# A change to a kernel

A Trainium2 kernel in raw Bass for eight cores. Each change is traced through the code before it is run; then its result is given, and at the end why.

## The inputs

From the reference program:

~~~python
kernel_name = 'mk_seq_postln_d1_jaxref_1024_66a343'
def setup_inputs(seed: int = 0):
    np.random.seed(seed)
    _w = jnp.asarray
    def _L0_attn_setup():
        import jax, jax.numpy as jnp
        import numpy as np
        B, N, D, H, BS = (4, 4096, 1024, 16, 64)
        key = jax.random.key(seed)
        ks = jax.random.split(key, 5)
        s = 0.02
        w = lambda k: jax.random.normal(k, (D, D), dtype=jnp.float32) * s
        return {'x': jax.random.normal(ks[0], (B, N, D), dtype=jnp.float32), 'Wq': w(ks[1]), 'bq': jnp.zeros((D,), jnp.float32), 'Wk': w(ks[2]), 'bk': jnp.zeros((D,), jnp.float32), 'Wv': w(ks[3]), 'bv': jnp.zeros((D,), jnp.float32), 'Wo': w(ks[4]), 'bo': jnp.zeros((D,), jnp.float32), 'global_indices': jnp.array([0, N // BS - 1], dtype=jnp.int32)}
    _L0_attn_in = _L0_attn_setup()
    def _L0_ffn_setup():
        import jax, jax.numpy as jnp
        import numpy as np
        B, S, D, H, E, K = (4, 2048, 1024, 4096, 4, 2)
        key = jax.random.key(seed)
        ks = jax.random.split(key, 7)
        s1 = 1.0 / np.sqrt(D)
        s2 = 1.0 / np.sqrt(H)
        return {'x': jax.random.normal(ks[0], (B, S, D), jnp.float32), 'w1': jax.random.uniform(ks[1], (E, D, H), jnp.float32, -s1, s1), 'b1': jax.random.uniform(ks[2], (E, H), jnp.float32, -s1, s1), 'w2': jax.random.uniform(ks[3], (E, H, D), jnp.float32, -s2, s2), 'b2': jax.random.uniform(ks[4], (E, D), jnp.float32, -s2, s2), 'wr': jax.random.uniform(ks[5], (D, E), jnp.float32, -s1, s1), 'br': jax.random.uniform(ks[6], (E,), jnp.float32, -s1, s1)}
    _L0_ffn_in = _L0_ffn_setup()
    _d = {
        "L0_attn_x": _L0_attn_in["x"],
        "L0_attn_Wq": _L0_attn_in["Wq"],
        "L0_attn_bq": _L0_attn_in["bq"],
        "L0_attn_Wk": _L0_attn_in["Wk"],
        "L0_attn_bk": _L0_attn_in["bk"],
        "L0_attn_Wv": _L0_attn_in["Wv"],
        "L0_attn_bv": _L0_attn_in["bv"],
        "L0_attn_Wo": _L0_attn_in["Wo"],
        "L0_attn_bo": _L0_attn_in["bo"],
        "L0_attn_global_indices": _L0_attn_in["global_indices"],
        "L0_ffn_w1": _L0_ffn_in["w1"],
        "L0_ffn_b1": _L0_ffn_in["b1"],
        "L0_ffn_w2": _L0_ffn_in["w2"],
        "L0_ffn_b2": _L0_ffn_in["b2"],
        "L0_ffn_wr": _L0_ffn_in["wr"],
        "L0_ffn_br": _L0_ffn_in["br"],
    }
    _x0 = _d["L0_attn_x"]
    _d["L0_attn_x"] = jax.random.normal(jax.random.fold_in(jax.random.key(seed), 1), (16, 2048, 1024), dtype=_x0.dtype)
    del _x0
    return _d
~~~

## The kernel

This version passes the check below. Parts that the changes do not touch are left out, as marked.

~~~python
from contextlib import ExitStack
import numpy as np
import concourse.bass as bass
import concourse.mybir as mybir
from concourse.bass_utils import run_bass_kernel_spmd
F32 = mybir.dt.float32
BF16 = mybir.dt.bfloat16
U32 = mybir.dt.uint32
AF = mybir.ActivationFunctionType
ALU = mybir.AluOpType
AX = mybir.AxisListType
N_CORES = 8
B_CORE = 2
SEQ = 2048
D = 1024
# ... lines 16 to 19 left out
E = 4
HID = 4096
TOK = B_CORE * SEQ
NPR = 8
NCH = SEQ // 128
NBLK = TOK // 128
TILE = 512
# ... lines 27 to 29 left out
NQ = [4 if o == "F" else 2 for o in ORDER]
QC = [sum(NQ[:j]) for j in range(NT + 1)]
# ... lines 32 to 45 stand in the diff
    "w1_ld0", "w1_ld1", "w1_ld2", "w1_ld3", "w1_ld4", "w1_ld5", "w1_ld6", "w1_ld7",
    "w2_ld0", "w2_ld1", "w2_ld2", "w2_ld3", "w2_ld4", "w2_ld5", "w2_ld6", "w2_ld7",
# ... lines 48 to 52 left out
def build_program(g_gather, g_keep):
    NK = len(g_keep)
    nc = bass.Bass("TRN2", target_bir_lowering=False)
    def hbm(name, shape, dt, kind="Internal"):
        return nc.dram_tensor(name, shape, dt, kind=kind).ap()
    IN = "ExternalInput"
    x_h = hbm("x", [TOK, D], F32, IN)
    xT_h = hbm("xT", [B_CORE, 4, 128, 8 * 512], F32, IN)
    wqk_h = hbm("wqk", [NPR, 128, 2 * D], F32, IN)
    wv_h = hbm("wv", [128, 8 * D], F32, IN)
    wo_h = hbm("wo", [128, 8 * D], F32, IN)
    bqk_h = hbm("bqk", [128, 16], F32, IN)
# ... lines 65 to 70 stand in the diff
    w2_h = hbm("w2", [8, E * 128, 4096], F32, IN)
    b2_h = hbm("b2", [E, D], F32, IN)
    y_h = hbm("y", [TOK, D], F32, "ExternalOutput")
    w1s = [hbm(f"w1s{k}", [E * 128, 4096], BF16) for k in range(8)]
    w2s = [hbm(f"w2s{k}", [E * 128, 4096], BF16) for k in range(8)]
    xs = hbm("xs", [TOK + TRASH, D], BF16)
    acc = [hbm(f"acc{i}", [TOK + TRASH, 512], F32) for i in range(2)]
    vt = hbm("vt", [VT * TILE, 2], U32)
    vt8 = vt.rearrange("(r q) w -> r (q w)", q=4)
    vt4 = vt.rearrange("(r q) w -> r (q w)", q=2)
    es = ExitStack()
    S = {n: es.enter_context(nc.semaphore(n)) for n in SEMS}
    def sb(es_, name, shape, dtype):
        return es_.enter_context(nc.sbuf_tensor(name, shape, dtype))
    def psum(name, shape, dtype):
        return es.enter_context(nc.psum_tensor(name, shape, dtype))
    ident = sb(es, "ident", [128, 128], BF16)
    ltri = sb(es, "ltri", [128, 128], BF16)
    ones_bf = sb(es, "ones_bf", [128, 128], BF16)
    ones32 = sb(es, "ones32", [128, 128], F32)
    epsc = sb(es, "epsc", [128, 1], F32)
    br_b = sb(es, "br_b", [128, E], F32)
    wts4 = sb(es, "wts4", [128, E], F32)
    ebase = sb(es, "ebase", [128, E], F32)
    k512 = sb(es, "k512", [128, 8], F32)
    iotu = sb(es, "iotu", [128, NT], F32)
    bse = sb(es, "bse", [128, 16], F32)
    iotp = sb(es, "iotp", [128, 1], F32)
# ... lines 99 to 104 stand in the diff
    mcar = sb(es, "mcar", [128, E], F32)
    mcar_bf = sb(es, "mcar_bf", [128, E], BF16)
    rtt = [sb(es, f"rtt{i}", [128, 8 * E], F32) for i in range(6)]
    rts = [sb(es, f"rts{i}", [128, 8], F32) for i in range(8)]
    vidx = sb(es, "vidx", [128, NT], U32)
    widx = sb(es, "widx", [128, NT], U32)
    dum = sb(es, "dum", [1, 1], F32)
    tab = sb(es, "tab", [128, 2 * QC[NT]], U32)
    es_a = ExitStack()
    wv = sb(es_a, "wv_sb", [128, 8 * D], BF16)
# ... lines 115 to 119 left out
    wo = sb(es_a, "wo_sb", [128, 8 * D], BF16)
    ctx = sb(es_a, "ctx", [128, NCH * D], BF16)
# ... lines 122 to 127 left out
    bq8 = sb(es_a, "bq8", [128, 8], F32)
# ... lines 129 to 133 left out
    ctxT = [sb(es_a, f"ctxT{i}", [128, D], BF16) for i in range(2)]
    xr = [sb(es_a, f"xr{i}", [128, D], F32) for i in range(3)]
    xb16 = [sb(es_a, f"xb16_{i}", [128, D], BF16) for i in range(2)]
    junk = sb(es_a, "junk", [128, D], BF16)
    with ExitStack() as e1:
        P = [sb(e1, f"P{i}", [128, 640], BF16) for i in range(3)]
        PT = [sb(e1, f"PT{i}", [128, 640], BF16) for i in range(2)]
# ... lines 141 to 149 stand in the diff
    bo_p = [ctx[:, 4 * D:5 * D], ctx[:, 5 * D:6 * D], ctx[:, 6 * D:7 * D]]
    junkF = junk.bitcast(F32)
    es_f = ExitStack()
# ... lines 153 to 173 left out
    psV = psum("psV", [128, 512], F32)
# ... lines 175 to 180 stand in the diff
        return [q2 for q2 in range(n2) if max(0, 2 * NQ[j] - 1 - n2 + q2) == at]
# ... lines 182 to 185 left out
    POS = {}
    nbank = [0, 0]
    def put(key, bank):
        POS[key] = (bank, nbank[bank])
# ... lines 190 to 243 left out
        return (0, 64) if keep[0] % 2 == 0 else (64, 128)
# ... lines 245 to 250 stand in the diff
        sp.dma_start(vt.rearrange("(t p q) w -> p t (q w)", p=128, q=4),
                     vinit.rearrange("p (t k) -> p t k", k=8)).then_inc(S["init_st"], 16)
        sp.dma_start(xs[TOK:TOK + TRASH, :].rearrange("(q p) d -> p q d", p=128),
                     zrow[:, :].unsqueeze(1).broadcast_to([128, 4, D])).then_inc(S["init_st"], 16)
        for i in range(2):
# ... lines 256 to 291 stand in the diff
                     b1_h.rearrange("(e p) k -> p e k", p=128)).then_inc(S["b1a_ld"], 16)
        for i in range(32):
            e, k = i // 8, i % 8
            if i:
                sp.wait_ge(S["csm"], 8 * i)
            if i == 0:
                sp.wait_ge(S["cast0"], 16 * 16)
# ... lines 299 to 316 left out
    def run_gpsimd(gp):
# ... lines 318 to 356 left out
        gp.affine_select(out=ident[:, :], in_=ident[:, :], compare_op=ALU.not_equal, fill=1.0,
                         base=0, pattern=[[-1, 128]], channel_multiplier=1)
        gp.affine_select(out=ltri[:, :], in_=ones_bf[:, :], compare_op=ALU.is_gt, fill=0.0,
                         base=0, pattern=[[1, 128]], channel_multiplier=-1).then_inc(S["const"], 1)
        jobs = [(w, s, k, e) for e in range(E) for k in range(8)
                for w, s in ((w1_h, w1s), (w2_h, w2s))]
        def cast(i):
            src, dst, k, e = jobs[i]
# ... lines 365 to 370 stand in the diff
                n = NPR * b + pr
# ... lines 372 to 374 left out
                if pr == NPR - 1 and b + 1 < B_CORE:
# ... lines 376 to 396 stand in the diff
        def load_rows(j):
# ... lines 398 to 405 left out
        def load_b1(j):
            if j:
                gp.wait_ge(S["h_act"], 32 * (j - 1) + 1)
            gp.indirect_dma_start(b1g[j % 2][:, :], None, b1_h,
                                  bass.IndirectOffsetOnAxis(ap=widx[:, j:j + 1], axis=0)).then_inc(S["b1_ld"], 16)
        def load_w(dst, srcs, sem, k, j):
            gp.indirect_dma_start(dst[:, 4096 * k:4096 * k + 4096], None, srcs[k],
                                  bass.IndirectOffsetOnAxis(ap=widx[:, j:j + 1], axis=0)).then_inc(S[f"{sem}{k}"], 16)
# ... lines 414 to 423 stand in the diff
        gp.wait_ge(S["vt_st"], 16 * 64)
# ... lines 425 to 463 left out
    def run_tensor(pe):
# ... lines 465 to 470 left out
        def kq_half(n, tt, which, half):
# ... lines 472 to 478 left out
            for dc in range(4 * half, 4 * half + 4):
                mm = pe.matmul(psP[bank][:, :], kq_col(n, which, dc),
                               xT[:, 4096 * tt + 512 * dc:4096 * tt + 512 * dc + 512], start=dc == 0, stop=dc == 7)
            if half:
                mm.then_inc(S[f"pp_ps{bank}"], 1)
        def kq_tile(n, tt, which):
            kq_half(n, tt, which, 0)
# ... lines 486 to 491 stand in the diff
                               wv[:, D * dc + 512 * half:D * dc + 512 * half + 512], start=dc == 0, stop=dc == 7)
            mm.then_inc(S[f"pp_ps{bank}"], 1)
        def scores(n, c):
            G = 16 * n + c
            if c == 0:
                bank, m = POS[("k", n, 3)]
                pe.wait_ge(S[f"pp_ev{bank}"], m + 1)
# ... lines 499 to 523 left out
        def turn(n, c):
            G = 16 * n + c
# ... lines 526 to 530 left out
            for u in range(2):
# ... lines 532 to 538 left out
                mm = pe.matmul(psT[:, o + 192:o + 320], p[:, 192:320], ident[:, :], start=True, stop=True,
                               is_transpose=True)
            mm.then_inc(S["t_ps"], 1)
        def values(n, c):
            G = 16 * n + c
            pe.wait_ge(S["pt_ev"], G + 1)
            if G:
                pe.wait_ge(S["nrm"], G)
            if c == 0:
# ... lines 548 to 553 stand in the diff
                o = 130 * u
                cl, ch = (c - 1) % NCH, (c + 1) % NCH
                pe.matmul(psV[:, o:o + 65], t[:, 0:128], vcol(c, h), start=u == 0, stop=False)
                pe.matmul(psV[64:128, o:o + 65], t[0:64, 128:192], vcol(ch, h)[0:64, :], start=False, stop=False)
                pe.matmul(psV[0:64, o:o + 65], t[64:128, 128:192], vcol(cl, h)[64:128, :], start=False, stop=False)
                mm = pe.matmul(psV[:, o + 65:o + 130], t[:, 192:320], vg[:, 65 * h:65 * h + 65], start=False,
                               stop=u == 1)
            mm.then_inc(S["pv_ps"], 1)
# ... lines 562 to 590 left out
        def ctx_turn(k):
# ... lines 592 to 600 left out
            for f in range(8):
                mm = pe.matmul(psT[:, 128 * f:128 * f + 128], ctx[:, D * c + 128 * f:D * c + 128 * f + 128],
                               ident[:, :], start=True, stop=True, is_transpose=True)
            mm.then_inc(S["ct_ps"], 1)
        def out_proj(k):
            c = k % NCH
            pe.wait_ge(S["ct_ev"], k + 1)
# ... lines 608 to 611 left out
            else:
# ... lines 613 to 618 stand in the diff
                    pe.matmul(psS[:, o:o + 512], ctxT[k % 2][:, 128 * dc:128 * dc + 128],
                              wo[:, D * dc + 512 * half:D * dc + 512 * half + 512], start=dc == 0, stop=False)
                pe.matmul(psS[:, o:o + 512], ones_bf[:, :], bo3[:, 512 * half:512 * half + 512], start=False,
                          stop=True).then_inc(S["o_ps"], 1)
        def ranks(g):
            pe.wait_ge(S["rt_m"], g + 1)
# ... lines 625 to 648 stand in the diff
            for n in range(NPR * b, NPR * b + NPR):
# ... lines 650 to 684 left out
            for c in range(NCH):
                k = NCH * b + c
                if b + 1 < B_CORE:
                    v_tile(b + 1, c, 0)
                    v_tile(b + 1, c, 1)
# ... lines 690 to 700 stand in the diff
            if QC[j] + q:
                pe.wait_ge(S["ft_ev"], QC[j] + q)
            else:
                pe.wait_ge(S["ct_ev"], NBLK)
            for dc in range(8):
                mm = pe.matmul(psT[:, 128 * dc:128 * dc + 128], xg[:, D * q + 128 * dc:D * q + 128 * dc + 128],
# ... lines 707 to 745 left out
        for half in range(2):
# ... lines 747 to 750 left out
    def run_scalar(ac):
        def q_evac(n, tt):
            bank, m = POS[("q", n, tt)]
            ac.wait_ge(S[f"pp_ps{bank}"], m + 1)
            if n == 0 and tt == 0:
                ac.wait_ge(S["bq8"], 1)
            ac.activation(qT[n % 2][:, 512 * tt:512 * tt + 512], psP[bank][:, :], AF.Identity,
                          bias=bq8[:, n % NPR:n % NPR + 1], scale=0.125).then_inc(S[f"pp_ev{bank}"], 1)
        def soft(n, c):
            G = 16 * n + c
# ... lines 761 to 768 stand in the diff
                              bias=nmx[G % 3][:, u:u + 1])
                a = ac.activation(P[G % 3][:, 320 * u + 192:320 * u + 320], psS[:, o + 192:o + 320], AF.Exp,
                                  bias=nmx[G % 3][:, 2 + u:3 + u])
            a.then_inc(S["exp"], 1)
        def turned(n, c):
            G = 16 * n + c
# ... lines 775 to 778 left out
        def row_soft(n, i, j):
            R = NK * n + i
# ... lines 781 to 794 left out
        for b in range(B_CORE):
# ... lines 796 to 814 left out
            def ctx_turned(k):
                ac.wait_ge(S["ct_ps"], k + 1)
                if k >= 2:
                    ac.wait_ge(S["o_ps"], 2 * (k - 1))
                ac.activation(ctxT[k % 2][:, :], psT[:, :], AF.Copy).then_inc(S["ct_ev"], 1)
            ctx_turned(NCH * b)
            for c in range(NCH):
# ... lines 822 to 846 stand in the diff
            w = 128 * NQ[j]
# ... lines 848 to 851 left out
            for hc in range(32):
# ... lines 853 to 856 left out
                ac.activation(hT[:, TILE * hc:TILE * hc + w], psS[:, 512 * (m % 4):512 * (m % 4) + w], AF.Gelu,
                              bias=b1g[j % 2][:, hc:hc + 1]).then_inc(S["h_act"], 1)
        for half in range(2):
# ... lines 860 to 871 left out
    def run_vector(v):
# ... lines 873 to 908 left out
        def maxes(n, c):
            G = 16 * n + c
# ... lines 911 to 913 left out
            s3 = psS[:, 1024 * (G % 2):1024 * (G % 2) + 1024].rearrange("p (u k) -> p u k", k=512)
            v.reduce_max(nmx[G % 3][:, 0:2], s3[:, :, 0:192], AX.X, negate=True)
            v.reduce_max(nmx[G % 3][:, 2:4], s3[:, :, 192:320], AX.X, negate=True).then_inc(S["mx"], 1)
# ... lines 917 to 924 stand in the diff
            v.reciprocal(rzt[:, :].unsqueeze(2), o4[:, :, 64:65]).then_inc(S["rz"], 1)
            v.wait_ge(S["rz"], G + 1)
            if G >= 2:
                v.wait_ge(S["ctx"], G - 1)
            v.tensor_tensor(ntmp[G % 2][:, :].rearrange("p (k w) -> p k w", w=64), o4[:, :, 0:64],
                            rzt[:, :].unsqueeze(2).broadcast_to([128, 4, 64]), ALU.mult).then_inc(S["nrm"], 1)
            v.wait_ge(S["nrm"], G + 1)
            parts = plain_parts(c)
# ... lines 933 to 942 left out
        def row_max(n, i, j):
            R = NK * n + i
# ... lines 945 to 955 left out
        def row_turned(n, i, half):
            R = NK * n + i
            bank, m = POS[("rt", n, i, half)]
            v.wait_ge(S[f"pp_ps{bank}"], m + 1)
            if R:
                before = (n, i - 1) if i else (n - 1, NK - 1)
                bank2, m2 = POS[("rv", *before)]
                v.wait_ge(S[f"pp_ps{bank2}"], m2 + 1)
            v.tensor_copy(PT_row[:, 1024 * half:1024 * half + 1024], psPb[bank][:, :]).then_inc(S[f"pp_ev{bank}"], 1)
        def row_normal(n, i):
            R, g = NK * n + i, g_keep[i]
            bank, m = POS[("rv", n, i)]
            v.wait_ge(S[f"pp_ps{bank}"], m + 1)
            v.reciprocal(rrzt[:, :], psP[bank][:, 64:65]).then_inc(S["rrz"], 1)
            v.wait_ge(S["rrz"], R + 1)
            for u in range(2):
                o = D * (g // 2) + 128 * (n % NPR) + 64 * u
# ... lines 973 to 1043 stand in the diff
        v.wait_ge(S["cst_ld"], 32)
        v.tensor_scalar(bq8[:, :], bqk[:, 0:8], 0.125, None, ALU.mult).then_inc(S["bq8"], 1)
        for tt in range(4):
            k_evac(0, tt)
# ... lines 1048 to 1053 stand in the diff
            rest = bo_r if i else bo_b
            v.tensor_copy(bo_p[i], rest).then_inc(S["bo_s"], 1)
            v.wait_ge(S["bo_s"], 2 * i + 1)
            v.tensor_copy(bo3[32 * i:32 * i + 1, :], bo_p[i][32 * i:32 * i + 1, :]).then_inc(S["bo3"], 1)
            v.tensor_tensor(bo_r, rest, bo_p[i], ALU.subtract).then_inc(S["bo_s"], 1)
            v.wait_ge(S["bo_s"], 2 * i + 2)
        for c in range(8, NCH):
# ... lines 1061 to 1066 stand in the diff
            for n in range(NPR * b, NPR * b + NPR):
                for c in range(NCH):
                    if c + 2 < NCH:
# ... lines 1070 to 1075 stand in the diff
                        if part[1] == 3:
                            g_copies(part[0])
                    if NK and c == 2:
# ... lines 1079 to 1096 left out
            if b + 1 < B_CORE:
                for tt in range(4):
                    k_evac(NPR, tt)
# ... lines 1100 to 1134 stand in the diff
        ne, ln, cum, dl = rts[0], rts[1], rts[2], rts[3]
        c48 = rtt[0][:, 0:32].rearrange("p (e k) -> p e k", k=8)
        step(v.tensor_copy(ne[:, 0:E], psV[:, 0:E]))
# ... lines 1138 to 1169 left out
        v.tensor_copy(vi3[:, :, 2:3], EJ[:, NFULL:NT].unsqueeze(2)).then_inc(S["idx"], 1)
# ... lines 1171 to 1175 left out
                          psT[:, :].rearrange("p (c t) -> p c t", t=128)).then_inc(S["ft_ev"], 1)
# ... lines 1177 to 1183 stand in the diff
        for q in range(NQ[0]):
# ... lines 1185 to 1257 left out
def kernel(L0_attn_x, L0_attn_Wq, L0_attn_bq, L0_attn_Wk, L0_attn_bk,
# ... lines 1259 to 1265 left out
    def f32(a):
        return np.ascontiguousarray(a, dtype=np.float32)
# ... lines 1268 to 1274 left out
    common = {
        "wqk": f32(wqk.transpose(3, 0, 1, 2, 4).reshape(NPR, 128, 2 * D)),
        "wv": by_part(L0_attn_Wv).reshape(128, 8 * D),
        "wo": by_part(L0_attn_Wo).reshape(128, 8 * D),
        "bqk": f32(np.concatenate([f32(L0_attn_bq).reshape(8, 128).T, f32(L0_attn_bk).reshape(8, 128).T], axis=1)),
# ... lines 1280 to 1285 stand in the diff
        "w2": f32(w2.reshape(8, E * 128, 4096)),
# ... lines 1287 to 1293 left out
        in_maps.append(dict(common, x=f32(shard.reshape(TOK, D)), xT=xT))
# ... lines 1295 to 1298 left out
~~~

## The check

Each version is built for the chip and then run in the instruction-level simulator with its race detector on. The run must end, and the outputs must be finite and agree with the reference within bounds. A version can fail by a data race, a semaphore race, a deadlock, NaN or inf, wrong values, a read of memory that it has not written, or a refusal by the build. The simulator fills memory that was never written with NaN and refuses most reads of bytes that still belong to an earlier tile. The race detector takes semaphore waits and drains, with what follows from them, as order. Queue order serves between TensorE's matmuls and transposes, except in the row-tile case below; on another engine it does not order a compute instruction's write after an earlier compute instruction's read, whatever the distance. It also counts as data races, when nothing orders them, two engines on one PSUM bank and 32-partition quadrant, reads included; two matmuls from different row tiles of one tiling mode into one bank and quadrant; and two Pool instructions in which different Q7 cores both read or both write the same 16 partitions, the cores being counted from each operand's start partition. A wait on an engine's compute instruction covers its earlier compute instructions. Most reads of SBUF or PSUM bytes last written under another tensor's name are refused, padding included.

## Change 1, to the kernel above

~~~diff
--- before.py
+++ after.py
@@ -32,14 +32,17 @@
 CS_HC = (1, 3, 4, 6, 7)
 CAP = TOK
 VT = 40
+GROUPS = ((0, 8), (8, 8), (16, 8), (24, 6), (30, 2))
+XLD = [(kind, NCH * b + c) for b in range(B_CORE) for kind in "wo" for c in range(NCH)]
+XIDX = {key: i for i, key in enumerate(XLD)}
 TRASH = 512
 SEMS = (
     "const", "vi", "cst_ld", "bo_ld", "bvb_ld", "wv_ld", "wo_ld", "wqk_ld0", "wqk_ld1",
-    "xt_ld0", "xt_ld1", "xt_ld2", "xt_ld3", "bq8", "init_st", "wrb_ld",
+    "xt_ld0", "xt_ld1", "xt_ld2", "xt_ld3", "bq8", "init_st", "wrb_ld", "rp_ld", "won_ld", "sm3", "wo_ps", "wow", "xws", "lg_ps", "lg_rd",
     "pp_ps0", "pp_ps1", "pp_ev0", "pp_ev1", "vg_cp", "g_cp", "gq_cp",
     "s_ps", "mx", "exp", "t_ps", "pt_ev", "pv_ps", "rz", "nrm", "ctx",
     "rmx", "rrz",
-    "ct_ps", "ct_ev", "o_ps", "r_add", "bst", "agg", "lnv", "rstd", "nmr", "x1", "lgt",
+    "ct_ps", "ct_ev", "o_ps", "r_add", "bst", "agg", "lnv", "rstd", "nmr", "x1",
     "xr_ld0", "xr_ld1", "xr_ld2", "bo_s", "bo3", "cvt", "acc_st0", "acc_st1", "acc_st2", "xs_st0", "xs_st1",
     "rt", "rt_m", "rt_d", "rt_e", "rk_ps", "rt_i", "mc", "vt_st", "cn_ps", "idx", "cz",
     "cast0", "castr",
@@ -65,6 +68,9 @@
     bv_h = hbm("bv", [D], F32, IN)
     bo_h = hbm("bo", [D], F32, IN)
     wr_h = hbm("wr", [E * D], F32, IN)
+    wrp_h = hbm("wrp", [128, 8 * E], F32, IN)
+    won_h = hbm("won", [128, 8 * D], F32, IN)
+    bop_h = hbm("bop", [128, 8], F32, IN)
     br_h = hbm("br", [E], F32, IN)
     w1_h = hbm("w1", [8, E * 128, 4096], F32, IN)
     b1_h = hbm("b1", [E * 128, 32], F32, IN)
@@ -99,6 +105,10 @@
     stat = [sb(es, f"stat{i}", [128, 12], F32) for i in range(2)]
     mv = [sb(es, f"mv{i}", [128, 4], F32) for i in range(2)]
     lgr = sb(es, "lgr", [128, NBLK * E], F32)
+    xw = sb(es, "xw", [128, NBLK * E], F32)
+    mva = sb(es, "mva", [128, NBLK * 4], F32)
+    wow = sb(es, "wow", [128, 8 * 3 * E], BF16)
+    wb = sb(es, "wb", [128, 2 * E], F32)
     dd = sb(es, "dd", [128, NBLK * 4], U32)
     slot = sb(es, "slot", [128, NBLK * 2], U32)
     msel = sb(es, "msel", [128, 8 * E], BF16)
@@ -141,9 +151,16 @@
         P_row = sb(e1, "P_row", [128, SEQ], BF16)
         PT_row = sb(e1, "PT_row", [128, SEQ], BF16)
         ntmp = [sb(e1, f"ntmp{i}", [128, 256], F32) for i in range(2)]
-    with ExitStack() as e2:
-        wr_b = sb(e2, "wr_b", [128, E * D], F32)
     es_a.close()
+    wr_b = wv.bitcast(F32)
+    won = ctx[:, 8 * D:16 * D]
+    wrp = ctx.bitcast(F32)[:, 3584:3584 + 32]
+    bop = ctx.bitcast(F32)[:, 3616:3624]
+    sm = ctx.bitcast(F32)[:, 3624:3664]
+    smr = ctx.bitcast(F32)[:, 3664:3704]
+    sm3 = ctx[:, 7424:7544]
+    wof = ctx.bitcast(F32)[:, 3800:3832]
+    wor = ctx.bitcast(F32)[:, 3840:3872]
     vinit = junk.bitcast(U32)[:, 0:VT * 8]
     zrow = xb16[0]
     bo_b, bo_r = ctx.bitcast(F32)[:, 0:D], ctx.bitcast(F32)[:, D:2 * D]
@@ -175,6 +192,11 @@
     gateF = tab.bitcast(F32)
     ddF = dd.bitcast(F32)
     NPAIRS = NPR * B_CORE
+    RANKS_AT = {}
+    for g, (k0, nb) in enumerate(GROUPS):
+        RANKS_AT.setdefault(min(k0 + nb, k0 - k0 % NCH + NCH - 1), []).append(g)
+    def n_acc(i):
+        return sum(1 for j in range(i % 3, i + 1, 3) if XLD[j][0] == "o")
     def next_rows(j, hf, q):
         n2 = NQ[j + 1] if j + 1 < NT else 0
         at = NQ[j] * hf + q
@@ -245,6 +267,8 @@
     def run_sync(sp):
         sp.dma_start(bqk[:, :], bqk_h).then_inc(S["cst_ld"], 16)
         sp.dma_start(br_b[:, :], br_h.partition_broadcast(128)).then_inc(S["cst_ld"], 16)
+        sp.dma_start(wrp, wrp_h).then_inc(S["rp_ld"], 16)
+        sp.dma_start(bop, bop_h).then_inc(S["rp_ld"], 16)
         sp.wait_ge(S["xt_ld3"], 16)
         sp.dma_start(bo_b, bo_h.partition_broadcast(128)).then_inc(S["bo_ld"], 16)
         sp.wait_ge(S["vi"], 2)
@@ -256,36 +280,39 @@
             sp.dma_start(acc[i][TOK:TOK + TRASH, :].rearrange("(q p) d -> p q d", p=128),
                          zrow.bitcast(F32)[:, 0:512].unsqueeze(1).broadcast_to([128, 4, 512])
                          ).then_inc(S["init_st"], 16)
-        def load_x(k):
-            if k >= 3:
-                sp.wait_ge(S[f"acc_st{k % 3}"], 32 * (k // 3))
-                sp.wait_ge(S["lgt"], E * (k - 2))
-            sp.dma_start(xr[k % 3][:, :], x_h[128 * k:128 * k + 128, :]).then_inc(S[f"xr_ld{k % 3}"], 16)
-        for k in range(3):
-            load_x(k)
+        def load_x(i):
+            if i >= 3:
+                kind, k = XLD[i - 3]
+                if kind == "w":
+                    sp.wait_ge(S["xws"], E * (k + 1))
+                else:
+                    sp.wait_ge(S[f"acc_st{i % 3}"], 32 * n_acc(i - 3))
+            k = XLD[i][1]
+            sp.dma_start(xr[i % 3][:, :], x_h[128 * k:128 * k + 128, :]).then_inc(S[f"xr_ld{i % 3}"], 16)
+        for i in range(3):
+            load_x(i)
         for b in range(B_CORE):
-            sp.wait_ge(S["pv_ps"], 128 * (b + 1))
-            sp.wait_ge(S["nrm"], 128 * (b + 1))
-            sp.wait_ge(S["ctx"], 128 * (b + 1))
-            if NK:
-                bank, m = POS[("rv", NPR * b + NPR - 1, NK - 1)]
-                sp.wait_ge(S[f"pp_ev{bank}"], m + 1)
+            for half in range(2):
+                bank, m = POS[("v", b, NCH - 1, half)]
+                sp.wait_ge(S[f"pp_ps{bank}"], m + 1)
             sp.dma_start(wr_b[:, :], wr_h.partition_broadcast(128)).then_inc(S["wrb_ld"], 16)
             for c in range(NCH):
+                load_x(XIDX["w", NCH * b + c] + 3)
+            for c in range(NCH):
                 k = NCH * b + c
+                i = XIDX["o", k]
                 sp.wait_ge(S["x1"], k + 1)
-                for i in range(2):
-                    sp.dma_start(acc[i][128 * k:128 * k + 128, :],
-                                 xr[k % 3][:, 512 * i:512 * i + 512]).then_inc(S[f"acc_st{k % 3}"], 16)
+                for h in range(2):
+                    sp.dma_start(acc[h][128 * k:128 * k + 128, :],
+                                 xr[i % 3][:, 512 * h:512 * h + 512]).then_inc(S[f"acc_st{i % 3}"], 16)
                 sp.wait_ge(S["cvt"], k + 1)
                 sp.dma_start(xs[128 * k:128 * k + 128, :], xb16[k % 2][:, :]).then_inc(S[f"xs_st{k % 2}"], 16)
-                if k + 3 < NBLK:
-                    load_x(k + 3)
+                if i + 3 < len(XLD):
+                    load_x(i + 3)
         sp.wait_ge(S["o_ps"], 2 * NBLK)
         sp.wait_ge(S["ct_ev"], NBLK)
-        sp.wait_ge(S["lgt"], E * NBLK)
         for i in range(3):
-            sp.wait_ge(S[f"acc_st{i}"], 32 * len(range(i, NBLK, 3)))
+            sp.wait_ge(S[f"acc_st{i}"], 32 * n_acc(len(XLD) - 3 + (i - len(XLD)) % 3))
         for i in range(2):
             sp.wait_ge(S[f"xs_st{i}"], 16 * 16)
         sp.dma_start(b1a[:, :].rearrange("p (e k) -> p e k", k=32),
@@ -365,6 +392,7 @@
             gp.dma_start(dst[k][128 * e:128 * e + 128, :],
                          src[k][128 * e:128 * e + 128, :]).then_inc(S["cast0" if e == 0 else "castr"], 16)
         load_wqk(1)
+        gp.dma_start(won, won_h).then_inc(S["won_ld"], 16)
         gp.dma_start(wo[:, :], wo_h).then_inc(S["wo_ld"], 16)
         for b in range(B_CORE):
             for pr in range(NPR):
@@ -376,21 +404,17 @@
                     bank, m = POS[("q", n, 3)]
                     gp.wait_ge(S[f"pp_ps{bank}"], m + 1)
                     load_xT(b + 1)
+                    gp.wait_ge(S["xws"], E * NCH * (b + 1))
+                    gp.dma_start(wv[:, :], wv_h).then_inc(S["wv_ld"], 16)
                 for i in range(4):
                     cast(4 * n + i)
-            for i in range(16):
-                if i == 0:
-                    gp.wait_ge(S["rt_i"], 2 * b + 1)
+            for g, (k0, nb) in enumerate(GROUPS):
+                if k0 // NCH == b:
+                    gp.wait_ge(S["rt_i"], g + 1)
                     gp.wait_ge(S["init_st"], 64)
-                j = 16 * 2 * b + i
-                gp.indirect_dma_start(vt, bass.IndirectOffsetOnAxis(ap=slot[:, j:j + 1], axis=0),
-                                      dd[:, 2 * j:2 * j + 2], None).then_inc(S["vt_st"], 16)
-            for i in range(16):
-                if i == 0:
-                    gp.wait_ge(S["rt_i"], 2 * b + 2)
-                j = 16 * (2 * b + 1) + i
-                gp.indirect_dma_start(vt, bass.IndirectOffsetOnAxis(ap=slot[:, j:j + 1], axis=0),
-                                      dd[:, 2 * j:2 * j + 2], None).then_inc(S["vt_st"], 16)
+                    for j in range(2 * k0, 2 * (k0 + nb)):
+                        gp.indirect_dma_start(vt, bass.IndirectOffsetOnAxis(ap=slot[:, j:j + 1], axis=0),
+                                              dd[:, 2 * j:2 * j + 2], None).then_inc(S["vt_st"], 16)
         def load_tab(j):
             gp.indirect_dma_start(tab[:, 2 * QC[j]:2 * QC[j + 1]], None, vt8 if NQ[j] == 4 else vt4,
                                   bass.IndirectOffsetOnAxis(ap=vidx[:, j:j + 1], axis=0)).then_inc(S["tab_ld"], 16)
@@ -414,10 +438,9 @@
         gp.wait_ge(S["idx"], 1)
         gp.wait_ge(S["cast0"], 16 * 16)
         gp.wait_ge(S["castr"], 48 * 16)
-        gp.wait_ge(S["lgt"], E * NBLK)
         gp.wait_ge(S["o_ps"], 2 * NBLK)
         for i in range(3):
-            gp.wait_ge(S[f"acc_st{i}"], 32 * len(range(i, NBLK, 3)))
+            gp.wait_ge(S[f"acc_st{i}"], 32 * n_acc(len(XLD) - 3 + (i - len(XLD)) % 3))
         for i in range(2):
             gp.wait_ge(S[f"xs_st{i}"], 16 * 16)
         load_w(w1sb, w1s, "w1_ld", 0, 0)
@@ -486,6 +509,8 @@
             kq_half(n, tt, which, 1)
         def v_tile(b, c, half):
             bank = claim(("v", b, c, half))
+            if c == 0 and half == 0:
+                pe.wait_ge(S["wv_ld"], 16 * (b + 1))
             for dc in range(8):
                 o = 4096 * (c // 4) + 512 * dc + 128 * (c % 4)
                 mm = pe.matmul(psP[bank][:, :], xT[:, o:o + 128],
@@ -548,6 +573,7 @@
                 pe.wait_ge(S["vg_cp"], n // NPR + 1)
                 if n == NPR:
                     pe.wait_ge(S["rt_i"], 2)
+                    pe.wait_ge(S["lg_rd"], NCH)
             for u in range(2):
                 h = 2 * (n % NPR) + u
                 t = PT[G % 2][:, 320 * u:320 * u + 320]
@@ -613,6 +639,15 @@
                 pe.wait_ge(S["r_add"], 2 * (k - 1))
             if k == 0:
                 pe.wait_ge(S["bo3"], 3)
+                pe.wait_ge(S["wow"], 1)
+            if k:
+                pe.wait_ge(S["lg_rd"], k)
+            for g in RANKS_AT.get(k - 1, ()):
+                pe.wait_ge(S["rt_i"], g + 1)
+            for dc in range(8):
+                mm = pe.matmul(psV[:, 288:300], ctxT[k % 2][:, 128 * dc:128 * dc + 128],
+                               wow[:, 12 * dc:12 * dc + 12], start=dc == 0, stop=dc == 7)
+            mm.then_inc(S["lg_ps"], 1)
             for half in range(2):
                 o = 1024 * (c % 2) + 512 * half
                 for dc in range(8):
@@ -625,24 +660,31 @@
             if g:
                 pe.wait_ge(S["mc"], g)
                 pe.wait_ge(S["rt_i"], g)
-            pe.wait_ge(S["nrm"], 128 * (g // 2 + 1))
-            r3 = psV[:, 0:32].rearrange("p (b e) -> p b e", e=E)
-            m3 = msel[:, :].rearrange("p (b e) -> p b e", e=E)
-            pe.matmul(psV[:, 0:32], ltri[:, :], msel[:, :], start=True, stop=False)
-            for i in range(8):
+            k0, nb = GROUPS[g]
+            pe.wait_ge(S["nrm"], 128 * (k0 // NCH + 1))
+            pe.wait_ge(S["lg_rd"], min(k0 + nb + 1, k0 - k0 % NCH + NCH))
+            pe.matmul(psV[:, 0:4 * nb], ltri[:, :], msel[:, 0:4 * nb], start=True, stop=False)
+            for i in range(nb):
                 pe.matmul(psV[:, 4 * i:4 * i + 4], ones_bf[:, :], mcar_bf[:, :], start=False, stop=False)
-            for i in range(7):
-                for i2 in range(i + 1, 8):
+            for i in range(nb - 1):
+                for i2 in range(i + 1, nb):
                     mm = pe.matmul(psV[:, 4 * i2:4 * i2 + 4], ones_bf[:, :], msel[:, 4 * i:4 * i + 4],
-                                   start=False, stop=i == 6)
+                                   start=False, stop=i == nb - 2)
             mm.then_inc(S["rk_ps"], 1)
         for tt in range(4):
             kq_tile(0, tt, 0)
             kq_tile(0, tt, 1)
-        pe.wait_ge(S["wv_ld"], 16)
         for c in range(NCH):
             v_tile(0, c, 0)
             v_tile(0, c, 1)
+        pe.wait_ge(S["won_ld"], 16)
+        pe.wait_ge(S["sm3"], 1)
+        for ic in range(8):
+            for oc in range(8):
+                pe.matmul(psV[:, 320 + 12 * ic:332 + 12 * ic], won[:, D * oc + 128 * ic:D * oc + 128 * ic + 128],
+                          sm3.rearrange("p (s k) -> p s k", k=40)[:, :, 4 * oc:4 * oc + 4], start=oc == 0, stop=oc == 7)
+        pe.matmul(psV[:, 416:440], ones_bf[:, :], sm3.rearrange("p (s k) -> p s k", k=40)[:, :, 32:40],
+                  start=True, stop=True).then_inc(S["wo_ps"], 1)
         for b in range(B_CORE):
             scores(NPR * b, 0)
             scores(NPR * b, 1)
@@ -690,11 +732,10 @@
                 if c + 1 < NCH:
                     ctx_turn(k + 1)
                 out_proj(k)
-                if c == 10:
-                    ranks(2 * b)
-            ranks(2 * b + 1)
-        pe.wait_ge(S["mc"], 4)
-        pe.wait_ge(S["rt_i"], 4)
+                for g in RANKS_AT.get(k, ()):
+                    ranks(g)
+        pe.wait_ge(S["mc"], len(GROUPS))
+        pe.wait_ge(S["rt_i"], len(GROUPS))
         pe.matmul(psV[:, 0:E], ones_bf[:, :], mcar_bf[:, :], start=True, stop=True).then_inc(S["cn_ps"], 1)
         def rows_turn(j, q):
             pe.wait_ge(S["xg_ld"], 16 * QC[j + 1])
@@ -761,8 +802,6 @@
             ac.wait_ge(S["mx"], G + 1)
             if G >= 3:
                 ac.wait_ge(S["t_ps"], G - 2)
-            if c == 0 and n == NPR:
-                ac.wait_ge(S["lgt"], E * NCH)
             for u in range(2):
                 o = 1024 * (G % 2) + 512 * u
                 ac.activation(P[G % 3][:, 320 * u:320 * u + 192], psS[:, o:o + 192], AF.Exp,
@@ -822,25 +861,24 @@
                 k = NCH * b + c
                 if c + 1 < NCH:
                     ctx_turned(k + 1)
-                i = k % 2
+                t = xr[XIDX["o", k] % 3]
+                m = 4 * k
                 ac.wait_ge(S["agg"], k + 1)
-                ac.activation(mv[i][:, 2:3], mv[i][:, 1:2], AF.Ln, bias=epsc[:, :]).then_inc(S["lnv"], 1)
+                ac.activation(mva[:, m + 2:m + 3], mva[:, m + 1:m + 2], AF.Ln, bias=epsc[:, :]).then_inc(S["lnv"], 1)
                 ac.wait_ge(S["lnv"], k + 1)
-                ac.activation(mv[i][:, 2:3], mv[i][:, 2:3], AF.Exp, scale=-0.5).then_inc(S["rstd"], 1)
+                ac.activation(mva[:, m + 2:m + 3], mva[:, m + 2:m + 3], AF.Exp, scale=-0.5).then_inc(S["rstd"], 1)
                 ac.wait_ge(S["nmr"], k + 1)
                 if k >= 2:
                     ac.wait_ge(S[f"xs_st{k % 2}"], 16 * (k // 2))
                 elif k == 0:
                     ac.wait_ge(S["init_st"], 64)
-                ac.activation(xb16[k % 2][:, :], xr[k % 3][:, :], AF.Identity, bias=mv[i][:, 3:4],
-                              scale=mv[i][:, 2:3]).then_inc(S["cvt"], 1)
-                ac.activation(xr[k % 3][:, :], xr[k % 3][:, :], AF.Identity, bias=mv[i][:, 3:4],
-                              scale=mv[i][:, 2:3]).then_inc(S["x1"], 1)
-                if c == 8:
-                    ac.wait_ge(S["rt_d"], 2 * b + 1)
-                    ac.activation(rts[5][:, :], rts[4][:, :], AF.Exp).then_inc(S["rt_e"], 1)
-            ac.wait_ge(S["rt_d"], 2 * b + 2)
-            ac.activation(rts[5][:, :], rts[4][:, :], AF.Exp).then_inc(S["rt_e"], 1)
+                ac.activation(xb16[k % 2][:, :], t[:, :], AF.Identity, bias=mva[:, m + 3:m + 4],
+                              scale=mva[:, m + 2:m + 3]).then_inc(S["cvt"], 1)
+                ac.activation(t[:, :], t[:, :], AF.Identity, bias=mva[:, m + 3:m + 4],
+                              scale=mva[:, m + 2:m + 3]).then_inc(S["x1"], 1)
+                for g in RANKS_AT.get(k, ()):
+                    ac.wait_ge(S["rt_d"], g + 1)
+                    ac.activation(rts[5][:, 0:GROUPS[g][1]], rts[4][:, 0:GROUPS[g][1]], AF.Exp).then_inc(S["rt_e"], 1)
         ac.wait_ge(S["b1a_ld"], 16)
         ac.activation(gb1a[:, :], b1a[:, :], AF.Gelu).then_inc(S["gb1a"], 1)
         for j in range(NT):
@@ -917,8 +955,6 @@
         def normal(n, c):
             G = 16 * n + c
             v.wait_ge(S["pv_ps"], G + 1)
-            if c == 0 and n == NPR:
-                v.wait_ge(S["lgt"], E * NCH)
             o4 = psV[:, 0:260].rearrange("p (k w) -> p k w", w=65)
             if G:
                 v.wait_ge(S["nrm"], G)
@@ -973,71 +1009,108 @@
                 cp = v.tensor_scalar(ctx[64 * (g % 2):64 * (g % 2) + 64, o:o + 64],
                                      psP[bank][64 * u:64 * u + 64, 0:64], rrzt[64 * u:64 * u + 64, :], None, ALU.mult)
             cp.then_inc(S[f"pp_ev{bank}"], 1)
-        def logits(k):
-            v.wait_ge(S["x1"], k + 1)
-            if k % NCH == 0:
-                v.wait_ge(S["wrb_ld"], 16 * (k // NCH + 1))
-            if k == 0:
+        def x_router(b, m):
+            k, e = NCH * b + m // E, m % E
+            i = XIDX["w", k]
+            v.wait_ge(S[f"xr_ld{i % 3}"], 16 * (i // 3 + 1))
+            if m == 0:
+                v.wait_ge(S["wrb_ld"], 16 * (b + 1))
+            if k == 0 and e == 0:
                 v.wait_ge(S["init_st"], 64)
-            for e in range(E):
-                if e or k:
-                    v.wait_ge(S["lgt"], E * k + e)
-                v.scalar_tensor_tensor(junk[:, :], xr[k % 3][:, :], 1.0, wr_b[:, D * e:D * e + D], ALU.mult,
-                                       ALU.mult, accum_out=lgr[:, E * k + e:E * k + e + 1]).then_inc(S["lgt"], 1)
+            else:
+                v.wait_ge(S["xws"], E * k + e)
+            v.scalar_tensor_tensor(junk[:, :], xr[i % 3][:, :], 1.0, wr_b[:, D * e:D * e + D], ALU.mult,
+                                   ALU.mult, accum_out=xw[:, E * k + e:E * k + e + 1]).then_inc(S["xws"], 1)
+        def in_three(parts, x, rest):
+            for i in range(3):
+                step(v.tensor_copy(parts[i], rest if i else x))
+                if i < 2:
+                    step(v.tensor_tensor(rest, rest if i else x, parts[i], ALU.subtract))
+        def router_small():
+            v.wait_ge(S["rp_ld"], 32)
+            step(v.tensor_copy(sm[:, 0:32], wrp))
+            w3 = wrp.rearrange("p (c e) -> p e c", e=E)
+            step(v.reduce_sum(sm[:, 32:36], w3, AX.X))
+            b3 = smr[:, 0:32].rearrange("p (e c) -> p e c", c=8)
+            step(v.tensor_tensor(b3, w3, bop.unsqueeze(1).broadcast_to([128, E, 8]), ALU.mult))
+            step(v.reduce_sum(sm[:, 36:40], b3, AX.X))
+            in_three([sm3[:, 40 * i:40 * i + 40] for i in range(3)], sm, smr)
+            v.memset(dum[:, :], 0.0).then_inc(S["sm3"], 1)
+        def router_out():
+            v.wait_ge(S["wo_ps"], 1)
+            step(v.reduce_sum(wof.rearrange("p (c e) -> p c e", e=E),
+                              psV[:, 320:416].rearrange("p (c s e) -> p c e s", s=3, e=E), AX.X))
+            step(v.reduce_sum(wb[:, :], psV[:, 416:440].rearrange("p (s k) -> p k s", s=3), AX.X))
+            w4 = wow[:, :].rearrange("p (c s e) -> p s c e", s=3, e=E)
+            in_three([w4[:, i] for i in range(3)], wof.rearrange("p (c e) -> p c e", e=E),
+                     wor.rearrange("p (c e) -> p c e", e=E))
+            v.memset(dum[:, :], 0.0).then_inc(S["wow"], 1)
         def step(op):
             nonlocal n_rt
             op.then_inc(S["rt"], 1)
             n_rt += 1
             v.wait_ge(S["rt"], n_rt)
-        def b84(t):
-            return t[:, :].rearrange("p (b e) -> p b e", e=E)
-        def wide(t):
-            return t[:, :].unsqueeze(2).broadcast_to([128, 8, E])
-        def each(t):
-            return t[:, :].unsqueeze(1).broadcast_to([128, 8, E])
         def choose(g):
+            k0, nb = GROUPS[g]
             if g:
                 v.wait_ge(S["rk_ps"], g)
                 v.wait_ge(S["rt_i"], g)
                 v.wait_ge(S["rt_e"], g)
-            v.wait_ge(S["lgt"], 8 * E * (g + 1))
+            v.wait_ge(S["lg_rd"], k0 + nb)
+            v.wait_ge(S["rstd"], k0 + nb)
+            def be(t):
+                return t[:, 0:E * nb].rearrange("p (b e) -> p b e", e=E)
+            def wide(t):
+                return t[:, 0:nb].unsqueeze(2).broadcast_to([128, nb, E])
+            def each(t):
+                return t[:, 0:E].unsqueeze(1).broadcast_to([128, nb, E])
             L, eq, sel1, L2, sel2, _ = rtt
             m1, mx, m2, mx2, df, e2, r1, g2 = rts
-            lg = lgr[:, 32 * g:32 * g + 32].rearrange("p (b e) -> p b e", e=E)
-            step(v.tensor_tensor(b84(L), lg, each(br_b), ALU.add))
-            step(v.reduce_max(m1[:, :], b84(L), AX.X))
-            step(v.tensor_tensor(b84(eq), b84(L), wide(m1), ALU.is_ge))
-            step(v.tensor_tensor(b84(eq), b84(eq), each(wts4), ALU.mult))
-            step(v.reduce_max(mx[:, :], b84(eq), AX.X))
-            step(v.tensor_tensor(b84(sel1), b84(eq), wide(mx), ALU.is_ge))
-            step(v.scalar_tensor_tensor(L2[:, :], sel1[:, :], -1e30, L[:, :], ALU.mult, ALU.add))
-            step(v.reduce_max(m2[:, :], b84(L2), AX.X))
-            step(v.tensor_tensor(b84(eq), b84(L2), wide(m2), ALU.is_ge))
-            step(v.tensor_tensor(b84(eq), b84(eq), each(wts4), ALU.mult))
-            step(v.reduce_max(mx2[:, :], b84(eq), AX.X))
-            step(v.tensor_tensor(b84(sel2), b84(eq), wide(mx2), ALU.is_ge))
-            v.tensor_tensor(msel[:, :], sel1[:, :], sel2[:, :], ALU.add).then_inc(S["rt_m"], 1)
-            v.tensor_tensor(df[:, :], m2[:, :], m1[:, :], ALU.subtract).then_inc(S["rt_d"], 1)
+            m4 = mva[:, 4 * k0:4 * (k0 + nb)].rearrange("p (b w) -> p b w", w=4)
+            q = slice(E * k0, E * (k0 + nb))
+            step(v.tensor_tensor(L[:, 0:E * nb], lgr[:, q], xw[:, q], ALU.add))
+            step(v.tensor_tensor(be(L), be(L), each(wb[:, E:2 * E]), ALU.add))
+            step(v.tensor_tensor(be(L2), m4[:, :, 0:1].broadcast_to([128, nb, E]), each(wb), ALU.mult))
+            step(v.tensor_tensor(be(L), be(L), be(L2), ALU.subtract))
+            step(v.tensor_tensor(be(L), be(L), m4[:, :, 2:3].broadcast_to([128, nb, E]), ALU.mult))
+            step(v.tensor_tensor(be(L), be(L), each(br_b), ALU.add))
+            step(v.reduce_max(m1[:, 0:nb], be(L), AX.X))
+            step(v.tensor_tensor(be(eq), be(L), wide(m1), ALU.is_ge))
+            step(v.tensor_tensor(be(eq), be(eq), each(wts4), ALU.mult))
+            step(v.reduce_max(mx[:, 0:nb], be(eq), AX.X))
+            step(v.tensor_tensor(be(sel1), be(eq), wide(mx), ALU.is_ge))
+            step(v.scalar_tensor_tensor(L2[:, 0:E * nb], sel1[:, 0:E * nb], -1e30, L[:, 0:E * nb], ALU.mult, ALU.add))
+            step(v.reduce_max(m2[:, 0:nb], be(L2), AX.X))
+            step(v.tensor_tensor(be(eq), be(L2), wide(m2), ALU.is_ge))
+            step(v.tensor_tensor(be(eq), be(eq), each(wts4), ALU.mult))
+            step(v.reduce_max(mx2[:, 0:nb], be(eq), AX.X))
+            step(v.tensor_tensor(be(sel2), be(eq), wide(mx2), ALU.is_ge))
+            v.tensor_tensor(msel[:, 0:E * nb], sel1[:, 0:E * nb], sel2[:, 0:E * nb], ALU.add).then_inc(S["rt_m"], 1)
+            v.tensor_tensor(df[:, 0:nb], m2[:, 0:nb], m1[:, 0:nb], ALU.subtract).then_inc(S["rt_d"], 1)
         def place(g):
+            k0, nb = GROUPS[g]
+            def be(t):
+                return t[:, 0:E * nb].rearrange("p (b e) -> p b e", e=E)
             L, eq, sel1, L2, sel2, vs = rtt
             m1, mx, m2, mx2, df, e2, r1, g2 = rts
             v.wait_ge(S["rt_e"], g + 1)
-            step(v.tensor_scalar(r1[:, :], e2[:, :], 1.0, None, ALU.add))
-            step(v.reciprocal(r1[:, :], r1[:, :]))
-            step(v.tensor_tensor(g2[:, :], e2[:, :], r1[:, :], ALU.mult))
-            d4 = ddF[:, 32 * g:32 * g + 32].rearrange("p (b k w) -> p b k w", k=2, w=2)
-            v.tensor_copy(d4[:, :, 0, 1], r1[:, :])
-            step(v.tensor_copy(d4[:, :, 1, 1], g2[:, :]))
+            step(v.tensor_scalar(r1[:, 0:nb], e2[:, 0:nb], 1.0, None, ALU.add))
+            step(v.reciprocal(r1[:, 0:nb], r1[:, 0:nb]))
+            step(v.tensor_tensor(g2[:, 0:nb], e2[:, 0:nb], r1[:, 0:nb], ALU.mult))
+            d4 = ddF[:, 4 * k0:4 * (k0 + nb)].rearrange("p (b k w) -> p b k w", k=2, w=2)
+            v.tensor_copy(d4[:, :, 0, 1], r1[:, 0:nb])
+            step(v.tensor_copy(d4[:, :, 1, 1], g2[:, 0:nb]))
             v.wait_ge(S["rk_ps"], g + 1)
-            step(v.tensor_tensor(b84(vs), psV[:, 0:32].rearrange("p (b e) -> p b e", e=E), each(ebase), ALU.add))
-            step(v.tensor_tensor(L[:, :], sel1[:, :], vs[:, :], ALU.mult))
-            step(v.reduce_sum(m1[:, :], b84(L), AX.X))
-            step(v.tensor_tensor(L[:, :], sel2[:, :], vs[:, :], ALU.mult))
-            step(v.reduce_sum(m2[:, :], b84(L), AX.X))
-            s3 = slot[:, 16 * g:16 * g + 16].rearrange("p (b k) -> p b k", k=2)
-            v.tensor_copy(s3[:, :, 0], m1[:, :])
-            v.tensor_copy(s3[:, :, 1], m2[:, :]).then_inc(S["rt_i"], 1)
-            step(v.reduce_sum(mx[:, 0:E], msel[:, :].rearrange("p (b e) -> p e b", e=E), AX.X))
+            step(v.tensor_tensor(be(vs), psV[:, 0:E * nb].rearrange("p (b e) -> p b e", e=E),
+                                 ebase[:, :].unsqueeze(1).broadcast_to([128, nb, E]), ALU.add))
+            step(v.tensor_tensor(L[:, 0:E * nb], sel1[:, 0:E * nb], vs[:, 0:E * nb], ALU.mult))
+            step(v.reduce_sum(m1[:, 0:nb], be(L), AX.X))
+            step(v.tensor_tensor(L[:, 0:E * nb], sel2[:, 0:E * nb], vs[:, 0:E * nb], ALU.mult))
+            step(v.reduce_sum(m2[:, 0:nb], be(L), AX.X))
+            s3 = slot[:, 2 * k0:2 * (k0 + nb)].rearrange("p (b k) -> p b k", k=2)
+            v.tensor_copy(s3[:, :, 0], m1[:, 0:nb])
+            v.tensor_copy(s3[:, :, 1], m2[:, 0:nb]).then_inc(S["rt_i"], 1)
+            step(v.reduce_sum(mx[:, 0:E], msel[:, 0:E * nb].rearrange("p (b e) -> p e b", e=E), AX.X))
             step(v.tensor_tensor(mcar[:, :], mcar[:, :], mx[:, 0:E], ALU.add))
             v.tensor_copy(mcar_bf[:, :], mcar[:, :]).then_inc(S["mc"], 1)
             v.wait_ge(S["mc"], g + 1)
@@ -1048,6 +1121,7 @@
         v.wait_ge(S["bvb_ld"], 16)
         for c in range(8):
             v_evac(0, c)
+        router_small()
         v.wait_ge(S["const"], 1)
         v.wait_ge(S["bo_ld"], 16)
         for i in range(3):
@@ -1061,6 +1135,7 @@
             v_evac(0, c)
         g_copies(0)
         vg_copies(0)
+        router_out()
         for b in range(B_CORE):
             maxes(NPR * b, 0)
             maxes(NPR * b, 1)
@@ -1070,6 +1145,9 @@
                         maxes(n, c + 2)
                     elif kq_in_pair(n):
                         maxes(n + 1, c + 2 - NCH)
+                    for m in range(E * NCH):
+                        if 7 * m // 4 == 16 * (n % NPR) + c:
+                            x_router(b, m)
                     part = kq_part(n, c)
                     if part and part[2] == 0 and part[3] == 1:
                         k_evac(part[0], part[1])
@@ -1100,35 +1178,36 @@
                 g_copies(NPR)
             for c in range(NCH):
                 k = NCH * b + c
-                i = k % 2
+                i, x = k % 2, XIDX["o", k]
                 if b + 1 < B_CORE:
                     v_evac(b + 1, c)
-                v.wait_ge(S[f"xr_ld{k % 3}"], 16 * (k // 3 + 1))
+                if c:
+                    for g in RANKS_AT.get(k - 1, ()):
+                        place(g)
+                v.wait_ge(S["lg_ps"], k + 1)
+                v.reduce_sum(lgr[:, E * k:E * k + E], psV[:, 288:300].rearrange(
+                    "p (s e) -> p e s", e=E), AX.X).then_inc(S["lg_rd"], 1)
+                v.wait_ge(S[f"xr_ld{x % 3}"], 16 * (x // 3 + 1))
                 for half in range(2):
                     v.wait_ge(S["o_ps"], 2 * k + half + 1)
                     o = 1024 * (c % 2) + 512 * half
-                    t = xr[k % 3][:, 512 * half:512 * half + 512]
+                    t = xr[x % 3][:, 512 * half:512 * half + 512]
                     v.tensor_tensor(t, psS[:, o:o + 512], t, ALU.add).then_inc(S["r_add"], 1)
                     v.wait_ge(S["r_add"], 2 * k + half + 1)
                     if k >= 2 and half == 0:
                         v.wait_ge(S["agg"], k - 1)
-                        v.wait_ge(S["x1"], k - 1)
                     v.bn_stats(stat[i][:, 6 * half:6 * half + 6], t).then_inc(S["bst"], 1)
                 v.wait_ge(S["bst"], 2 * k + 2)
-                v.bn_aggr(mv[i][:, 0:2], stat[i][:, :]).then_inc(S["agg"], 1)
-                if c:
-                    logits(k - 1)
+                v.bn_aggr(mva[:, 4 * k:4 * k + 2], stat[i][:, :]).then_inc(S["agg"], 1)
                 v.wait_ge(S["rstd"], k + 1)
                 v.wait_ge(S["agg"], k + 1)
-                v.scalar_tensor_tensor(mv[i][:, 3:4], mv[i][:, 0:1], -1.0, mv[i][:, 2:3], ALU.mult,
-                                       ALU.mult).then_inc(S["nmr"], 1)
-                if c == 8:
-                    choose(2 * b)
-                if c == 12:
-                    place(2 * b)
-            logits(NCH * b + NCH - 1)
-            choose(2 * b + 1)
-            place(2 * b + 1)
+                v.scalar_tensor_tensor(mva[:, 4 * k + 3:4 * k + 4], mva[:, 4 * k:4 * k + 1], -1.0,
+                                       mva[:, 4 * k + 2:4 * k + 3], ALU.mult, ALU.mult).then_inc(S["nmr"], 1)
+                for g, (k0, nb) in enumerate(GROUPS):
+                    if k == k0 + nb - 1:
+                        choose(g)
+            for g in RANKS_AT[NCH * b + NCH - 1]:
+                place(g)
             if b + 1 < B_CORE:
                 vg_copies(b + 1)
         v.wait_ge(S["cn_ps"], 1)
@@ -1177,7 +1256,7 @@
         n_cs = 0
         v.wait_ge(S["o_ps"], 2 * NBLK)
         for i in range(3):
-            v.wait_ge(S[f"acc_st{i}"], 32 * len(range(i, NBLK, 3)))
+            v.wait_ge(S[f"acc_st{i}"], 32 * n_acc(len(XLD) - 3 + (i - len(XLD)) % 3))
         for i in range(2):
             v.wait_ge(S[f"xs_st{i}"], 16 * 16)
         v.memset(cacc[:, :], 0.0).then_inc(S["cz"], 1)
@@ -1280,6 +1359,9 @@
         "bv": f32(L0_attn_bv),
         "bo": f32(L0_attn_bo),
         "wr": f32(f32(L0_ffn_wr).T.reshape(E * D)),
+        "wrp": f32(f32(L0_ffn_wr).reshape(8, 128, E).transpose(1, 0, 2).reshape(128, 8 * E)),
+        "won": f32(f32(L0_attn_Wo).reshape(8, 128, D).transpose(1, 0, 2).reshape(128, 8 * D)),
+        "bop": f32(f32(L0_attn_bo).reshape(8, 128).T),
         "br": f32(L0_ffn_br),
         "w1": f32(w1.reshape(8, E * 128, 4096)),
         "b1": f32(f32(L0_ffn_b1).reshape(E, 32, 128).transpose(0, 2, 1).reshape(E * 128, 32)),
~~~

### Trace

1. Hunks in order.
   - Constants: `GROUPS`, `XLD`, `XIDX`; semaphores rp_ld, won_ld, sm3, wo_ps, wow, xws, lg_ps, lg_rd added, `lgt` removed.
   - Inputs `wrp`, `won`, `bop`. SBUF `xw`, `mva`, `wow`, `wb`; `wr_b` becomes a view of `wv`, and small tables become views of `ctx`.
   - `RANKS_AT` and `n_acc`.
   - SP: two small loads, `load_x` over 64 entries, earlier `wr_b` load.
   - Pool: `won` load, `wv` reload, scatter by group.
   - PE: `wv_ld` wait, Wo·wr matmuls in psV 320:440, logit matmul in psV 288:300, ranks by group.
   - ACT: `mva` statistics, exp by group, one wait dropped.
   - DVE: `x_router`, `router_small`, `router_out`, `choose`/`place` by group, `lgt` waits dropped.
   - Host: three arrays.

2. Do the ctx views overlap? In bf16 columns: bo_b/bo_r 0:4096, bo_p 4096:7168, wrp 7168:7232, bop 7232:7248, sm 7248:7328, smr 7328:7408, sm3 7424:7544, wof 7600:7664, wor 7680:7744, won 8192:16384. They are disjoint and inside 16384. All are the same tensor `ctx`, so names agree. DVE first writes attention results in `normal`, after `router_out`, which waits `wo_ps`. PE's reads of won and sm3 are finished by then.

3. `wr_b = wv.bitcast(F32)`: 8192 bf16 are 4096 fp32 = E·D, an exact fit. SP waits for both `("v", b, 15, half)` tiles before writing, so PE's wv reads are done. Pool reloads wv after `xws` reaches 64, when all batch 0 products have read `wr_b`. PE's `v_tile(1,0,0)` waits `wv_ld` 32. The second `wr_b` load waits for the batch 1 V tiles. Every overwrite closes.

4. x buffers. XLD has w0–w15 at 0–15, o0–o15 at 16–31, w16–w31 at 32–47, o16–o31 at 48–63. Before batch 0's stores SP issues loads 0–18; load 18 waits `xws` 64. At k=0, i=16, load 19 waits acc_st1 ≥ 32·n_acc(16)=32, which the two stores of i=16 supply. Load 32 waits acc_st2 ≥ 32·5 (17, 20, 23, 26, 29). Load 34 follows i=31. Batch 1 begins at load 35 with xws 68 and reaches 50 with xws 128. For i=32, DVE waits xr_ld2 ≥ 176; loads 2, 5, …, 32 number 11. The final waits use entries 63, 61 and 62, with residues 0, 1 and 2. Each count matches.

5. Can `x_router` stall the pipeline? m runs at 7m//4; m=63 gives 110, pair 6, chunk 14. It needs SP loads, wrb_ld, init_st 64 for the first product and otherwise the previous xws. Pool's wait for 64 is at pair 7. For batch 1, wrb_ld 32 needs V tiles made in batch 0's output loop, before DVE reaches pair 8. No cycle. `x_router` first writes `junk` after init_st 64, then each write waits on the previous xws.

6. Small router. `in_three` waits after each operation. The sm3 view [128,3,4] feeds 12 output columns; 96 columns at 320:416 and 24 at 416:440 stay within psV's 512. Each start clears only bits, so finished groups keep their data; the Trainium skill's PSUM page says `first_mm` clears bits and not data. PE consumes sm3 after all V tiles. DVE gives sm3 after eight chunk evacuations, continues through the rest and waits for wo_ps last, so there is no circle. The dum memset increments after a completed step. Its other users are not printed.

7. Can `values(0,0)` overwrite psV while `router_out` reads it? Its vg_cp wait is satisfied before `router_out`. The other wait, pt_ev, closes it: router_out's waited steps precede maxes, then mx, exp, t_ps and the P-transpose evacuation.

8. Algebra. `won` is natural Wo, rows on partitions; `won[:, D*oc+128*ic:...]` contracts over the first axis of Wo, giving weights by its second axis. That fits an output x·Woᵀ; `by_part`, which orders `wo`, is left out. Logits become rstd·(attn·wr + x·wr + bo·wr − mean·Σwr) + br. `wb` holds Σwr in 0:4 and bo·wr in 4:8, as `choose` uses them. The three bf16 parts retain nearly fp32 weight precision, and both projections use bf16 Wo. The sums close.

9. Group schedule: RANKS_AT is 8→0, 15→1, 24→2, 30→3, 31→4. For group 0, choose runs after k=7; PE ranks after out_proj(8), waiting lg_rd min(9,16)=9, so DVE's read of logit 8 is done. ACT exponentiates at k=8. DVE places before its logit read at k=9, while PE's out_proj(9) waits rt_i 1. DVE first needs V tile 9, issued after ranks(0) and before out_proj(9), so progress holds. For group 1, ranks waits lg_rd 16, choose is after k=15 and place after the loop. Group 3 ends at 29, ranks at 30 with lg_rd 31, place at 31, then choose(4). Group 4 has nb=2: the pair loop runs i=0, i2=1 and defines `mm`. Cycles do not appear.

10. psV bank between PE and DVE in this phase: each logit group waits `lg_rd` ≥ k, and after a rank group also rt_i. Pair 8's values wait rt_i 2 and lg_rd 16. The remaining boundary is out_proj(0) or out_proj(16) after the last `normal`. For batch 0 the V tile claims follow k_evac on DVE, issued after all normals. For batch 1 the order goes through `ct_ev` and `ctx_turn`, whose waits are left out. It must read ctx of the last pair, but whether it waits for all 128 is unseen.

11. Removed `lgt` waits. The soft and normal waits protected P and ntmp against the old overlaid `wr_b`; that overlay is gone. Dropping the bn_stats wait on x1 is covered because mva has four columns per block; stat reuse still waits agg k−1. ctxT reuse waits o_ps, issued after the logit matmuls on PE. Before FFN loads overlay es_a, SP has waited xws 128, and Pool's acc_st waits inherit that. xw reads in `choose` follow many later completed DVE waits.

12. Scatter: 2·32 = 64 DMAs match vt_st 16·64. dd and slot are complete before rt_i. The added persistent buffers are about 1.2 KiB per partition while a 16 KiB overlay vanishes. The mixed-dtype subtract and the Pool casting load are legal for their engines: the Trainium skill's DMA page ties casts to GpSimd issue.

13. The riskiest new access is the logit matmul's write of psV beside DVE reads: `pe.wait_ge(S["lg_rd"], k)` and the rt_i waits close it within the phase, with the batch 1 entry resting on an unseen wait. No printed line produces a failure, so the forecast is a pass.

Verdict before the run: it passes the check (chance of passing: 70 in 100).

### Result

The version passed the check. It also gave the right result on a Trainium2 chip.

## Why change 1 passed

A near version failed with a data race:

~~~text
PsumBankConflict: PSUM bank conflict (core 0): PE WRITE(psV) and the earlier DVE READ(psV) both use PSUM bank 7, partitions 0-31, and nothing orders them: the earlier instruction is DVE instruction #911 and engine PE is only synchronized with DVE instructions through #910.
Prior Instruction I-33855 : DVE TensorReduce out=[dt.float32@lgr_set:[[128, 128], [1, 4]]] in=[dt.float32@psV_set+288:[[512, 128], [1, 4], [4, 3]]] op=AluOpType.add axis=AxisListType.X  update:S[lg_rd]++1
[cut]
~~~

From that version to this one:

~~~diff
--- before.py
+++ after.py
@@ -195,9 +195,5 @@
     RANKS_AT = {}
     for g, (k0, nb) in enumerate(GROUPS):
-        RANKS_AT.setdefault(min(k0 + nb + 1, k0 - k0 % NCH + NCH - 1), []).append(g)
-    PLACE_AT = {}
-    for g, (k0, nb) in enumerate(GROUPS):
-        if k0 + nb + 2 < k0 - k0 % NCH + NCH:
-            PLACE_AT.setdefault(k0 + nb + 2, []).append(g)
+        RANKS_AT.setdefault(min(k0 + nb, k0 - k0 % NCH + NCH - 1), []).append(g)
     def n_acc(i):
         return sum(1 for j in range(i % 3, i + 1, 3) if XLD[j][0] == "o")
@@ -645,8 +641,10 @@
                 pe.wait_ge(S["bo3"], 3)
                 pe.wait_ge(S["wow"], 1)
-            if k >= 2:
-                pe.wait_ge(S["lg_rd"], k - 1)
+            if k:
+                pe.wait_ge(S["lg_rd"], k)
+            for g in RANKS_AT.get(k - 1, ()):
+                pe.wait_ge(S["rt_i"], g + 1)
             for dc in range(8):
-                mm = pe.matmul(psV[:, 288 + 16 * (k % 2):300 + 16 * (k % 2)], ctxT[k % 2][:, 128 * dc:128 * dc + 128],
+                mm = pe.matmul(psV[:, 288:300], ctxT[k % 2][:, 128 * dc:128 * dc + 128],
                                wow[:, 12 * dc:12 * dc + 12], start=dc == 0, stop=dc == 7)
             mm.then_inc(S["lg_ps"], 1)
@@ -665,4 +663,5 @@
             k0, nb = GROUPS[g]
             pe.wait_ge(S["nrm"], 128 * (k0 // NCH + 1))
+            pe.wait_ge(S["lg_rd"], min(k0 + nb + 1, k0 - k0 % NCH + NCH))
             pe.matmul(psV[:, 0:4 * nb], ltri[:, :], msel[:, 0:4 * nb], start=True, stop=False)
             for i in range(nb):
@@ -1183,6 +1182,9 @@
                 if b + 1 < B_CORE:
                     v_evac(b + 1, c)
+                if c:
+                    for g in RANKS_AT.get(k - 1, ()):
+                        place(g)
                 v.wait_ge(S["lg_ps"], k + 1)
-                v.reduce_sum(lgr[:, E * k:E * k + E], psV[:, 288 + 16 * i:300 + 16 * i].rearrange(
+                v.reduce_sum(lgr[:, E * k:E * k + E], psV[:, 288:300].rearrange(
                     "p (s e) -> p e s", e=E), AX.X).then_inc(S["lg_rd"], 1)
                 v.wait_ge(S[f"xr_ld{x % 3}"], 16 * (x // 3 + 1))
@@ -1198,6 +1200,4 @@
                 v.wait_ge(S["bst"], 2 * k + 2)
                 v.bn_aggr(mva[:, 4 * k:4 * k + 2], stat[i][:, :]).then_inc(S["agg"], 1)
-                for g in PLACE_AT.get(k, ()):
-                    place(g)
                 v.wait_ge(S["rstd"], k + 1)
                 v.wait_ge(S["agg"], k + 1)
@@ -1207,7 +1207,6 @@
                     if k == k0 + nb - 1:
                         choose(g)
-            for g, (k0, nb) in enumerate(GROUPS):
-                if k0 // NCH == b and g not in sum(PLACE_AT.values(), []):
-                    place(g)
+            for g in RANKS_AT[NCH * b + NCH - 1]:
+                place(g)
             if b + 1 < B_CORE:
                 vg_copies(b + 1)
~~~

The weakest place is bank psV in the output loop. PE writes logits there while DVE reads earlier logits, and ranks and `place` use the same bank. The rule, given by the message and by the Trainium skill's PSUM page, is that two engines on one bank and quadrant must be ordered, whatever the columns.

The near version used two column slots, `288 + 16 * (k % 2)`, and let PE run one block ahead of DVE's reads with `if k >= 2: pe.wait_ge(S["lg_rd"], k - 1)`. Different columns still share bank 7. Its ranks had no `lg_rd` wait at all. The message names DVE's `TensorReduce` on `psV_set+288`, the one that updates `lg_rd`, as unordered before a PE write, with PE synchronized only through #910. The PE instruction is cut off, but the read's output `lgr_set` has no offset, so the read is block 0's. PE's next write of psV is the logit matmul of out_proj(1), which the `k >= 2` test leaves without a wait.

Here out_proj waits `pe.wait_ge(S["lg_rd"], k)`, so the previous logit read is done. Ranks waits `min(k0 + nb + 1, k0 - k0 % NCH + NCH)`: 9, 16, 25, 31, 32 for the five groups, each one more than its rank block. After ranks, `pe.wait_ge(S["rt_i"], g + 1)` holds the next logit matmul until `place` has read psV, and `place` was moved ahead of DVE's `lg_ps` wait so that this does not deadlock.

The trace in hindsight. The forecast was right. Steps 9 and 10 decided it: the `lg_rd` and `rt_i` waits keep PE and DVE apart on psV, and the early `place` keeps progress.

Step 4's counts hold: `load_x(XIDX["w", 15] + 3)` is load 18, and load 35 waits for entry 32, block 16, 4·17 = 68.

The pass settles for the simulator step 10's unseen batch 1 entry into psV, and step 6's other uses of `dum`. Step 8's order of `wo` rested on left-out `by_part`; right values settle it.

To carry over. When a change adds a small matmul output to a PSUM bank another engine still reads, check each PE write against every read of that bank and quadrant, not just of its columns, and check that the reader's order lets the added wait be met.
